# A change to a kernel

A Trainium2 kernel in raw Bass. Each change is traced through the code before it is run; then its result is given, and at the end why.

## The inputs

The reference program's inputs, by name, type and shape:

~~~text
L0_attn_x: float32 [1, 1024, 256]
L0_attn_w_qkv: float32 [256, 768]
L0_attn_w_out: float32 [256, 256]
L0_attn_decay_param: float32 [16]
L0_ffn_router_w: float32 [8, 256]
L0_ffn_w_gate_up: float32 [8, 256, 1024]
L0_ffn_w_down: float32 [8, 512, 256]
L0_ffn_shared_gate_up: float32 [256, 1024]
L0_ffn_shared_down: float32 [512, 256]
~~~

## The kernel

This version passes the check below. Parts that the changes do not touch are left out, as marked.

~~~python
from contextlib import ExitStack
import concourse.bass as bass
from concourse import mybir
ALU = mybir.AluOpType
ACT = mybir.ActivationFunctionType
AX = mybir.AxisListType
F32 = mybir.dt.float32
F32R = mybir.dt.float32r
BF16 = mybir.dt.bfloat16
I32 = mybir.dt.int32
P = 128
HEADS = 16
EPS_LN = 1e-5
EPS_DEN = 1e-6
SLOTS = 144
HS = SLOTS // 2
WARM = 14
def build(nc, x, w_qkv, w_out, decay_param, router_w, w_gate_up, w_down, shared_gate_up, shared_down, out):
    _, T, D = x.shape
    E, _, F2 = w_gate_up.shape
    F = F2 // 2
    NT = T // P
    KC = D // P
    FC = F // P
    NH = T // 512
    TH = NT // NH
    HC = HEADS // KC
    HD = D // HEADS
    TILES = (T + E * (SLOTS - 1)) // SLOTS
    STEPS = (T - 1) // SLOTS
    ROWS = (TILES + 2) * SLOTS
    x_rows = x.rearrange("a (i p) d -> p (a i) d", p=P)
    out_rows = out.rearrange("a (i p) d -> p (a i) d", p=P)
    sorted_rows = nc.dram_tensor("sorted_rows", (ROWS, D), F32, kind="Internal").ap()
    rden_rows = nc.dram_tensor("rden_rows", (NT * D, P), F32, kind="Internal").ap()
    with ExitStack() as ctx:
        def sb(name, shape, dt):
            return ctx.enter_context(nc.sbuf_tensor(name, shape, dt))
        def sem(name):
            return ctx.enter_context(nc.semaphore(name))
        ident = sb("ident", [P, P], F32)
        before = sb("before", [P, P], BF16)
        ones = sb("ones", [P, P], BF16)
        nothing = sb("nothing", [P, P], BF16)
# ... lines 45 to 47 left out
        spread = sb("spread", [HEADS, KC, P], F32)
# ... lines 49 to 54 left out
        ZK = 16
        ZW = ROWS * D // P // ZK
        zeros = sb("zeros", [P, ZW], F32)
        x_sb = sb("x_sb", [P, NT, D], F32)
        xn = sb("xn", [P, NT, D], F32)
        bn = sb("bn", [P, NT, 6], F32)
        mv = sb("mv", [P, NT, 2], F32)
# ... lines 62 to 65 left out
        rstd = sb("rstd", [P, NT], F32)
        shift = sb("shift", [P, NT], F32)
        xT_hi = sb("xT_hi", [P, KC, T], F32R)
        xT_lo = sb("xT_lo", [P, KC, T], F32R)
        router = sb("router", [E, D], F32)
        rT = sb("rT", [P, KC, 2, E], F32R)
# ... lines 72 to 89 left out
        wqkv = sb("wqkv", [P, KC, 3 * D], F32)
        wqkv_hi = sb("wqkv_hi", [P, KC, 3 * D], F32R)
        wqkv_lo = sb("wqkv_lo", [P, KC, 3 * D], F32R)
# ... lines 93 to 96 left out
        dec_h = sb("dec_h", [HEADS, 1], F32)
        decay = sb("decay", [P, KC], F32)
# ... lines 99 to 120 left out
        early = wqkv[:, :, :].rearrange("p c n -> p (c n)")
        xg = early[0:HS, 0:2 * D].rearrange("p (j d) -> p j d", j=2)
        xgT = k_sb[:, 0:KC * SLOTS].rearrange("p (c s) -> p c s", c=KC)
        hr = early[:, 2 * D:2 * D + FC * SLOTS].rearrange("p (f s) -> p f s", f=FC)
        lrow = early[0:2 * E, 0:T].rearrange("p (n t) -> p n t", n=NH)
        second_hi = wqkv_hi[:, :, :].rearrange("p c n -> p (c n)")
        second_lo = wqkv_lo[:, :, :].rearrange("p c n -> p (c n)")
        sdn_hi = second_hi[:, 0:FC * D].rearrange("p (f d) -> p f d", f=FC)
# ... lines 129 to 136 left out
        ps = ctx.enter_context(nc.psum_tensor("ps", [P, 8, 512], F32))
        ROUTE = 6
        logit_ps = ps[:, 7, 0:NT * 2 * E].rearrange("p (i h e) -> p e i h", h=2, e=E)
        rank_ps = ps[:, ROUTE, 128:128 + NT * E]
        count_ps = ps[:, ROUTE, 192:192 + NT * E]
        s_x = [sem(f"s_x{n}") for n in range(2 * NH)]
        s_router = sem("s_router")
        s_dec = sem("s_dec")
        s_wqkv = sem("s_wqkv")
        s_wout = sem("s_wout")
        s_sgu = sem("s_sgu")
        s_sdn = sem("s_sdn")
# ... lines 149 to 154 left out
        s_rstd = sem("s_rstd")
        s_xn = sem("s_xn")
        s_xna = sem("s_xna")
        s_xT = sem("s_xT")
        s_rT = sem("s_rT")
        s_rhi = sem("s_rhi")
        s_rlo = sem("s_rlo")
        s_xhi = sem("s_xhi")
        s_xlo = sem("s_xlo")
        s_lrow = sem("s_lrow")
        s_lcopy = sem("s_lcopy")
        s_logit = sem("s_logit")
        s_top = sem("s_top")
        s_gexp = sem("s_gexp")
# ... lines 169 to 171 left out
        s_plan = sem("s_plan")
        s_xs = sem("s_xs")
        s_scatter = sem("s_scatter")
        s_whk = sem("s_whk")
        s_whi = sem("s_whi")
        s_wlo = sem("s_wlo")
        s_dece = sem("s_dece")
        s_dech = sem("s_dech")
        s_decp = sem("s_decp")
        s_qkv = sem("s_qkv")
        s_er = sem("s_er")
        s_kv = sem("s_kv")
        s_q = sem("s_q")
# ... lines 185 to 223 left out
        s_dve = sem("s_dve")
# ... lines 225 to 227 left out
        gate_bank = [4, 0, 2, 4] + [2, 0, 4, 2]
        def three(o, w_hi, w_lo, m_hi, m_lo, start, stop):
            nc.tensor.matmul(o, w_hi, m_hi, start=start, stop=False)
            nc.tensor.matmul(o, w_hi, m_lo, start=False, stop=False)
            return nc.tensor.matmul(o, w_lo, m_hi, start=False, stop=stop)
        @block.sync
        def _(sp):
            for n in range(2 * NH):
                two = slice(2 * n, 2 * n + 2)
                sp.dma_start(x_sb[:, two, :], x_rows[:, two, :]).then_inc(s_x[n], 16)
            sp.dma_start(router[:, :], router_w).then_inc(s_router, 16)
            sp.dma_start(dec_in[:, :], decay_param.rearrange("(h o) -> h o", o=1)).then_inc(s_dec, 16)
            sp.dma_start(wqkv[:, :, :], w_qkv.rearrange("(c p) n -> p c n", p=P)).then_inc(s_wqkv, 16)
            sp.wait_ge(s_wqkv, 16)
            sp.dma_start(sgu[:, :, :], shared_gate_up.rearrange("(c p) n -> p c n", p=P)).then_inc(s_sgu, 16)
            sp.wait_ge(s_const, 1)
            sp.dma_start(sorted_rows.rearrange("r d -> (r d)").rearrange("(p k w) -> p k w", p=P, k=ZK),
                         zeros[:, :].unsqueeze(1).broadcast_to([P, ZK, ZW])).then_inc(s_zero, 16)
            sp.dma_start(sdn[:, :, :], shared_down.rearrange("(c p) n -> p c n", p=P)).then_inc(s_sdn, 16)
            sp.dma_start(wout[:, :, :], w_out.rearrange("(c p) n -> p c n", p=P)).then_inc(s_wout, 16)
            for e in range(2):
                sp.dma_start(gu[e][:, :, :], gu_dram[e]).then_inc(s_gu[e], 16)
                sp.dma_start(dn[e][:, :, :], dn_dram[e]).then_inc(s_dn[e], 16)
            def refill(i, p):
                done = sp.value_load(plan[0:1, bass.ds(2 * i + p, 1)], min_val=1, max_val=TILES)
                sp.wait_ge(s_gup, 2 * done)
                sp.dma_start(gu[p][:, :, :], gu_dram[bass.ds(2 * i + (p + 2), 1)].rearrange("e p c n -> p (e c) n")).then_inc(s_gu[p], 16)
                sp.wait_ge(s_down, done)
                sp.dma_start(dn[p][:, :, :], dn_dram[bass.ds(2 * i + (p + 2), 1)].rearrange("e p c n -> p (e c) n")).then_inc(s_dn[p], 16)
            sp.wait_ge(s_scatter, 16 * NT)
            sp.wait_ge(s_wlo, 3)
            sp.dma_start(xg, sorted_rows[SLOTS:2 * SLOTS, :].rearrange("(j p) d -> p j d", p=HS)).then_inc(s_xg0, 16)
            sp.wait_ge(s_rdTc, 1)
            sp.dma_start(rden_rows.rearrange("(q d) t -> q d t", d=HD), rdT[:, :].unsqueeze(1).broadcast_to([NT * HEADS, HD, P])).then_inc(s_rdram, 16)
            sp.wait_ge(s_plan, 1)
            with sp.Fori(0, E // 2 - 1) as i:
                for p in range(2):
                    refill(i, p)
            sp.wait_ge(s_rdram, 16)
            for c in range(KC):
                sp.dma_start(rspread[:, c, :].rearrange("p (i t) -> p i t", i=NT),
                             rden_rows.rearrange("(i c p) t -> c p i t", c=KC, p=P)[c]).then_inc(s_spread, 16)
            for i in range(NT):
                sp.wait_ge(s_fin, i + 1)
                sp.dma_start(out_rows[:, i, :], x_sb[:, i, :]).then_inc(s_out, 16)
            sp.wait_ge(s_out, 16 * NT)
        @block.gpsimd
        def _(pool):
            pool.memset(eps[:, :], EPS_LN)
            pool.memset(zeros[:, :], 0.0).then_inc(s_const, 1)
            pool.memset(ident[:, :], 0.0).then_inc(s_const, 1)
            pool.memset(ones[:, :], 1.0).then_inc(s_const, 1)
            pool.memset(nothing[:, :], 0.0)
            pool.memset(head_of[:, :], 1.0).then_inc(s_const, 1)
            pool.memset(spread[:, :, :], 1.0).then_inc(s_const, 1)
            pool.wait_ge(s_const, 5)
            pool.affine_select(out=ident[:, :], in_=ident[:, :], compare_op=ALU.not_equal, fill=1.0,
# ... lines 285 to 305 left out
            pool.tensor_copy(em[:, :], em_int[:, :]).then_inc(s_const, 1)
            pool.tensor_copy(steps[:, :, 1:], steps_int[:, :, 1:]).then_inc(s_const, 1)
            pool.memset(steps[:, :, 0:1], -1.0).then_inc(s_const, 1)
            for k, j in enumerate((1, 2, 0)):
                if k == 0:
                    pool.wait_ge(s_whk, 1)
                else:
                    pool.wait_ge(s_whi, k)
                cols = slice(j * D, (j + 1) * D)
                pool.tensor_tensor(wqkv_lo[:, :, cols], wqkv[:, :, cols], wqkv_hi[:, :, cols].bitcast(F32), ALU.subtract).then_inc(s_wlo, 1)
            def sgu_low(c):
                for h in range(2):
                    pool.wait_ge(s_shi, 2 * c + (h + 1))
                    cols = slice(h * F, (h + 1) * F)
                    pool.tensor_tensor(sgu_lo[:, c, cols], sgu[:, c, cols], sgu_hi[:, c, cols].bitcast(F32), ALU.subtract).then_inc(s_slo, 1)
            sgu_low(0)
            pool.wait_ge(s_zero, 16)
# ... lines 323 to 327 left out
            pool.wait_ge(s_qmin, 1)
            pool.tensor_tensor(q_sb[:, c, n * 512:(n + 1) * 512], ez[:, 1, :], rz[:, 1, :], ALU.add).then_inc(s_q, 1)
            sgu_low(1)
            pool.wait_ge(s_slot, 1)
            for i in range(NT):
                pool.wait_ge(s_xs, i + 1)
                pool.indirect_dma_start(sorted_rows, bass.IndirectOffsetOnAxis(ap=slot_row[:, i:i + 1], axis=0),
                                        xn[:, i, :], None).then_inc(s_scatter, 16)
            pool.wait_ge(s_q, 2 * NH)
            for c in range(KC):
                pool.tensor_tensor(kvsum[:, c, :], q_sb[:, c, :], kvsum[:, c, :], ALU.mult).then_inc(s_qkv_sum, 1)
            pool.wait_ge(s_plan, 1)
            total = pool.value_load(plan[0:1, E - 1:E], min_val=E, max_val=TILES)
# ... lines 341 to 347 left out
            pool.wait_ge(s_phi, 2)
            pool.tensor_tensor(wout_lo, wout[:, :, :], wout_hi.bitcast(F32), ALU.subtract).then_inc(s_plo, 1)
            pool.wait_ge(s_ystore, 16 * total + 32)
            pool.sem_inc(s_stored, 1)
# ... lines 352 to 358 left out
        @block.scalar
        def _(act):
            A = nc.scalar.activation
            def norm(n):
                act.wait_ge(s_rstd, n + 1)
                for i in (n * TH + 2, n * TH + 3):
                    A(xn[:, i, :], x_sb[:, i, :], ACT.Identity, scale=rstd[:, i:i + 1], bias=shift[:, i:i + 1]).then_inc(s_xna, 1)
            def x_hi(n):
                act.wait_ge(s_xT, TH * (n + 1))
                for c in range(KC):
                    A(xT_hi[:, c, n * 512:(n + 1) * 512], ps[:, 4 + c, :], ACT.Copy).then_inc(s_xhi, 1)
            act.wait_ge(s_const, 1)
            A(root_eps[:, :], eps[:, :], ACT.Sqrt)
            act.wait_ge(s_var, 1)
            A(sd[:, 0:TH], mv[:, 0:TH, 1], ACT.Sqrt, bias=eps[:, 0:1]).then_inc(s_sd, 1)
            norm(0)
            act.wait_ge(s_rT, 1)
            A(rT[:, :, 0, :], ps[:, 7, 0:KC * E].rearrange("p (c e) -> p c e", e=E), ACT.Copy).then_inc(s_rhi, 1)
            x_hi(0)
            act.wait_ge(s_wqkv, 16)
            for j in (2, 0):
                A(wqkv_hi[:, :, j * D:(j + 1) * D], wqkv[:, :, j * D:(j + 1) * D], ACT.Copy).then_inc(s_whi, 1)
            act.wait_ge(s_var, 2)
            A(sd[:, TH:NT], mv[:, TH:NT, 1], ACT.Sqrt, bias=eps[:, 0:1]).then_inc(s_sd, 1)
            norm(1)
            act.wait_ge(s_dec, 16)
            A(dec_e[:, :], dec_in[:, :], ACT.Exp, scale=-1.0).then_inc(s_dece, 1)
            def scale_tokens(tiles):
                act.wait_ge(s_xT, NT)
                act.wait_ge(s_slot, 1)
                for i in tiles:
                    A(xn[:, i, :], xn[:, i, :], ACT.Identity, scale=gate[:, i:i + 1]).then_inc(s_xs, 1)
            for a in range(2 * NH):
                if a == 2:
                    act.wait_ge(s_top, 1)
                    A(gexp[:, :], top[:, :], ACT.Exp, scale=-1.0).then_inc(s_gexp, 1)
                for j, t in ((0, 3 * a), (1, 3 * a + 2)):
                    act.wait_ge(s_qkv, t + 1)
                    if a >= 1:
                        act.wait_ge((s_kv, s_q)[j], a)
                    A(ez[:, j, :], ps[:, t % 4, :], ACT.Exp)
                    A(rz[:, j, :], ps[:, t % 4, :], ACT.Relu).then_inc(s_er, 1)
                    if t == 0:
                        x_hi(1)
                    if t == 3:
                        act.wait_ge(s_wlo, 3)
                        act.wait_ge(s_lrow, NH)
                        A(lrow[:, 1, :], ps[0:2 * E, ROUTE, :], ACT.Copy).then_inc(s_lcopy, 1)
                    if t in (8, 9):
                        scale_tokens({8: range(0, 3), 9: range(3, NT)}[t])
                if a < KC:
                    act.wait_ge(s_sgu, 16)
                    for h in range(2):
                        A(sgu_hi[:, a, h * F:(h + 1) * F], sgu[:, a, h * F:(h + 1) * F], ACT.Copy).then_inc(s_shi, 1)
            def sorted_copy(done, bank):
                act.wait_ge(s_xgT, done)
                A(xgT, ps[:, bank, 0:KC * SLOTS].rearrange("p (c s) -> p c s", c=KC), ACT.Copy).then_inc(s_xgc, 1)
            def shared_silu(n):
                for f in range(FC + 1):
# ... lines 418 to 423 left out
                    if n == 0 and f == FC - 1:
                        act.wait_ge(s_sdn, 16)
                        A(sdn_hi, sdn[:, :, :], ACT.Copy).then_inc(s_phi, 1)
                        act.wait_ge(s_wout, 16)
                        A(wout_hi, wout[:, :, :], ACT.Copy).then_inc(s_phi, 1)
                    if n == 1 and f < KC:
                        act.wait_ge(s_att, f + 1)
                        A(att_hi[:, f, :], kvsum[:, f, :], ACT.Copy).then_inc(s_atth, 1)
                    if n == 0 and f == FC:
                        sorted_copy(1, 7)
                        act.wait_ge(s_rdT, 1)
                        A(rdT[:, :], ps[:, ROUTE, 0:P], ACT.Copy).then_inc(s_rdTc, 1)
                    if f >= 1:
                        act.wait_ge(s_sh, k)
                        A(hT_hi[n][:, f - 1, :], h_sb[:, (k - 1) % 2, :], ACT.Copy).then_inc(s_shh, 1)
            act.wait_ge(s_wlo, 3)
            shared_silu(0)
            act.wait_ge(s_q, 2 * NH)
            act.wait_ge(s_plan, 1)
            total = act.value_load(plan[0:1, E - 1:E], min_val=E, max_val=TILES)
            with act.Fori(0, total) as t:
# ... lines 445 to 448 left out
                act.wait_ge(s_down, t + 1)
                A(yT[:, :, :], ps[:, 5:7, 0:SLOTS], ACT.Copy).then_inc(s_yT, 1)
            shared_silu(1)
        @block.vector
        def _(dve):
            steps_done = [0]
            def mark(ins):
                steps_done[0] += 1
                ins.then_inc(s_dve, 1)
                return steps_done[0]
            def need(step):
                dve.wait_ge(s_dve, step)
            def link(ins):
                need(mark(ins))
            V = nc.vector
            def statistics(i):
                if i % 2 == 0:
                    dve.wait_ge(s_x[i // 2], 16)
                return V.bn_stats(bn[:, i, :], x_sb[:, i, :])
            def variances(n):
                for i in range(n * TH, (n + 1) * TH):
                    ins = V.bn_aggr(mv[:, i, :], bn[:, i, :])
                ins.then_inc(s_var, 1)
                dve.wait_ge(s_var, n + 1)
                h = slice(n * TH, (n + 1) * TH)
                V.tensor_scalar(ve[:, h], mv[:, h, 1], EPS_LN, None, ALU.add)
            def normalise(n):
                h = slice(n * TH, (n + 1) * TH)
                dve.wait_ge(s_sd, n + 1)
                link(V.reciprocal(rs[:, h], sd[:, h]))
                link(V.scalar_tensor_tensor(rt[:, h], rs[:, h], -0.5, rs[:, h], ALU.mult, ALU.mult))
                link(V.tensor_tensor(rt[:, h], rt[:, h], ve[:, h], ALU.mult))
                link(V.scalar_tensor_tensor(rstd[:, h], rt[:, h], 1.5, rs[:, h], ALU.add, ALU.mult))
                V.scalar_tensor_tensor(shift[:, h], mv[:, h, 0], -1.0, rstd[:, h], ALU.mult, ALU.mult).then_inc(s_rstd, 1)
                for i in (n * TH, n * TH + 1):
                    V.tensor_scalar(xn[:, i, :], x_sb[:, i, :], mv[:, i, 0:1], rstd[:, i:i + 1], ALU.subtract, ALU.mult).then_inc(s_xn, 1)
            def x_lo(n):
                cols = slice(n * 512, (n + 1) * 512)
                for c in range(KC):
                    dve.wait_ge(s_xhi, 2 * n + c + 1)
                    V.tensor_tensor(xT_lo[:, c, cols], ps[:, 4 + c, :], xT_hi[:, c, cols].bitcast(F32), ALU.subtract).then_inc(s_xlo, 1)
            em_b = em[:, :].unsqueeze(2).broadcast_to([P, E, NT])
            flat = "p e i -> p (e i)"
            def choose():
                dve.wait_ge(s_logit, 1)
                link(V.tensor_reduce(logits[:, :, :], logit_ps, AX.X, ALU.add))
                V.tensor_reduce(top[:, :], logits[:, :, :].rearrange("p e i -> p i e"), AX.X, ALU.max).then_inc(s_top, 1)
                dve.wait_ge(s_top, 1)
                link(V.tensor_tensor(is_top[:, :, :], logits[:, :, :], top[:, :].unsqueeze(1).broadcast_to([P, E, NT]), ALU.is_equal))
                dve.wait_ge(s_const, 19)
                link(V.tensor_tensor(cand[:, :, :], is_top[:, :, :], em_b, ALU.mult))
                link(V.tensor_reduce(first[:, :], cand[:, :, :].rearrange("p e i -> p i e"), AX.X, ALU.min))
                V.tensor_tensor(chosen[:, :, :], em_b, first[:, :].unsqueeze(1).broadcast_to([P, E, NT]), ALU.is_equal).then_inc(s_chosen, 1)
            def place():
                dve.wait_ge(s_rank, 1)
# ... lines 504 to 524 left out
            link(ins)
            variances(0)
            normalise(0)
            dve.wait_ge(s_wqkv, 16)
            V.tensor_copy(wqkv_hi[:, :, D:2 * D], wqkv[:, :, D:2 * D]).then_inc(s_whk, 1)
            dve.wait_ge(s_rhi, 1)
            V.tensor_tensor(rT[:, :, 1, :], ps[:, 7, 0:KC * E].rearrange("p (c e) -> p c e", e=E),
                            rT[:, :, 0, :].bitcast(F32), ALU.subtract).then_inc(s_rlo, 1)
            statistics(TH)
            statistics(TH + 1)
            x_lo(0)
            statistics(TH + 2)
            link(statistics(TH + 3))
            variances(1)
            normalise(1)
            dve.wait_ge(s_wlo, 3)
            dve.wait_ge(s_lrow, 1)
            V.tensor_copy(lrow[:, 0, :], ps[0:2 * E, ROUTE, :]).then_inc(s_lcopy, 1)
            dve.wait_ge(s_dece, 1)
            link(V.tensor_scalar(dec_1[:, :], dec_e[:, :], 1.0, None, ALU.add))
            V.reciprocal(dec_h[:, :], dec_1[:, :]).then_inc(s_dech, 1)
            for a in range(2 * NH):
                n, c = a // 2, a % 2
# ... lines 548 to 550 left out
                link(V.scalar_tensor_tensor(k_sb[:, :], ez[:, 0, :], 1.0, rz[:, 0, :], ALU.min, ALU.add))
                dve.wait_ge(s_qkv, 3 * a + 2)
                V.tensor_tensor(kv_sb[:, :], k_sb[:, :], ps[:, (3 * a + 1) % 4, :], ALU.mult).then_inc(s_kv, 1)
                if a == 0:
                    x_lo(1)
                    dve.wait_ge(s_decp, 1)
                    link(V.tensor_copy(decay[:, :], ps[:, 7, 64:64 + KC]))
                if a == 1:
                    choose()
                V.tensor_tensor_scan(ksum[:, c, cols], rate, k_sb[:, :], ksum[:, c, n * 512 - 1:n * 512] if n else 0.0, ALU.mult, ALU.add)
# ... lines 561 to 564 left out
                if a != 1:
                    dve.wait_ge(s_er, 2 * a + 2)
                    V.scalar_tensor_tensor(q_sb[:, c, cols], ez[:, 1, :], 1.0, rz[:, 1, :], ALU.min, ALU.add).then_inc(s_q, 1)
            def q_ksum(c, n):
                cols = slice(n * 512, (n + 1) * 512)
                V.tensor_tensor(ksum[:, c, cols], q_sb[:, c, cols], ksum[:, c, cols], ALU.mult).then_inc(s_qk, 1)
            def shared_hidden(n, f):
                k = n * FC + f
                if f < FC:
                    dve.wait_ge(s_ss, k + 1)
                    dve.wait_ge(s_sg, 2 * k + 2)
                    if k >= 2:
                        dve.wait_ge(s_shl, k - 1)
                    V.tensor_tensor(h_sb[:, k % 2, :], silu_sb[n][:, k % 2, :], ps[:, gate_bank[k] + 1, :], ALU.mult).then_inc(s_sh, 1)
                if f >= 1:
                    dve.wait_ge(s_shh, k)
                    V.tensor_tensor(hT_lo[n][:, f - 1, :], h_sb[:, (k - 1) % 2, :], hT_hi[n][:, f - 1, :].bitcast(F32), ALU.subtract).then_inc(s_shl, 1)
            dve.wait_ge(s_slo, 4)
            dve.wait_ge(s_q, 2 * NH)
            for c in range(KC):
                q_ksum(c, 0)
# ... lines 586 to 595 left out
            dve.wait_ge(s_phi, 2)
            V.tensor_tensor(sdn_lo, sdn[:, :, :], sdn_hi.bitcast(F32), ALU.subtract).then_inc(s_plo, 1)
            def rows_copy(t):
                dve.wait_ge(s_yback, t + 1)
                dve.wait_ge(s_ystore, 16 * t + 16)
                V.tensor_copy(yrow[:, :, :].rearrange("p j d -> p (j d)"), ps[0:HS, 7, :]).then_inc(s_yrow, 1)
            dve.wait_ge(s_plan, 1)
            total = dve.value_load(plan[0:1, E - 1:E], min_val=E, max_val=TILES)
            with dve.Fori(0, total) as t:
                for h in range(2):
                    dve.wait_ge(s_silu, 2 * t + (h + 1))
                    V.tensor_tensor(hr[:, 2 * h:2 * h + 2, :].rearrange("p f s -> p (f s)"), act_sb[:, h, 0:2 * SLOTS],
                                    ps[:, 2 * h + 1, 0:2 * SLOTS], ALU.mult).then_inc(s_hr, 1)
                    if h == 0:
                        rows_copy(t)
# ... lines 611 to 613 left out
            for c in range(KC):
                V.tensor_tensor(kvsum[:, c, :], kvsum[:, c, :], rspread[:, c, :], ALU.mult).then_inc(s_att, 1)
            for f in range(FC + 1):
                shared_hidden(1, f)
                if f < KC:
                    dve.wait_ge(s_atth, f + 1)
                    V.tensor_tensor(att_lo[:, f, :], kvsum[:, f, :], att_hi[:, f, :].bitcast(F32), ALU.subtract).then_inc(s_attl, 1)
            for i in range(TH):
                dve.wait_ge(s_acc, i + 1)
                V.tensor_tensor(x_sb[:, i, :], x_sb[:, i, :], ps[:, 4 + i, 0:D], ALU.add).then_inc(s_sum, 1)
            dve.wait_ge(s_gather, 16 * NT)
            for i in range(NT):
                if i < TH:
                    dve.wait_ge(s_sum, i + 1)
                V.tensor_tensor(x_sb[:, i, :], x_sb[:, i, :], y_tok[:, i, :], ALU.add).then_inc(s_fin if i < TH else s_sum, 1)
            for i in range(TH, NT):
                dve.wait_ge(s_acc, i + 1)
                dve.wait_ge(s_sum, i + 1)
                V.tensor_tensor(x_sb[:, i, :], x_sb[:, i, :], ps[:, 4 + i % TH, 0:D], ALU.add).then_inc(s_fin, 1)
        @block.tensor
        def _(pe):
            mm = nc.tensor.matmul
            tr = nc.tensor.transpose
            def transpose_tokens(n):
                for j in range(TH):
                    i = n * TH + j
                    if j < 2:
                        pe.wait_ge(s_xn, 2 * n + j + 1)
                    else:
                        pe.wait_ge(s_xna, 2 * n + j - 1)
                    if n and j == 0:
                        pe.wait_ge(s_xlo, 2)
                    for c in range(KC):
                        ins = tr(ps[:, 4 + c, j * P:(j + 1) * P], xn[:, i, c * P:(c + 1) * P], ident[:, :])
                    ins.then_inc(s_xT, 1)
            def router_logits(n):
                pe.wait_ge(s_rlo, 1)
                pe.wait_ge(s_xlo, 2 * n + 2)
                if n:
                    pe.wait_ge(s_lcopy, 1)
                cols = slice(n * 512, (n + 1) * 512)
                both = ps[0:2 * E, ROUTE, :]
                mm(both, rT[:, 0, :, :].rearrange("p h e -> p (h e)"), xT_hi[:, 0, cols], start=True, stop=False)
                for c in range(KC):
                    mm(both[0:E, :], rT[:, c, 0, :], xT_lo[:, c, cols], start=False, stop=False, skip_group_check=True)
                mm(both, rT[:, 1, :, :].rearrange("p h e -> p (h e)"), xT_hi[:, 1, cols], start=False, stop=True).then_inc(s_lrow, 1)
            def transpose_logits():
                pe.wait_ge(s_q, 1)
                pe.wait_ge(s_lcopy, NH)
                for i in range(NT):
                    n, j = i // TH, i % TH
                    ins = tr(ps[:, 7, i * 2 * E:(i + 1) * 2 * E], lrow[:, n, j * P:(j + 1) * P], ident[0:2 * E, 0:2 * E])
                ins.then_inc(s_logit, 1)
            def ranks():
                pe.wait_ge(s_chosen, 1)
                pick = chosen[:, :, :].rearrange("p e i -> p (e i)")
                mm(rank_ps, before[:, :], pick, start=True, stop=True)
                mm(count_ps, ones[:, :], pick, start=True, stop=True).then_inc(s_rank, 1)
            def qkv_tile(t):
                a, j = t // 3, (1, 2, 0)[t % 3]
                n, c = a // 2, a % 2
                if t == 0:
                    pe.wait_ge(s_whk, 1)
                else:
                    if t < 3:
                        pe.wait_ge(s_whi, t)
                    pe.wait_ge(s_xlo, 2 * n + 2)
                if t >= 4:
                    u = t - 4
                    if u % 3 == 1:
                        pe.wait_ge(s_kv, u // 3 + 1)
                    else:
                        pe.wait_ge(s_er, 2 * (u // 3) + (1 if u % 3 == 0 else 2))
                rows = slice(n * 512, (n + 1) * 512)
                cols = slice(j * D + c * P, j * D + (c + 1) * P)
                o = ps[:, t % 4, :]
                def hi_hi():
                    for kc in range(KC):
                        if t == 0:
                            pe.wait_ge(s_xhi, kc + 1)
                        mm(o, wqkv_hi[:, kc, cols], xT_hi[:, kc, rows], start=(kc == 0), stop=False)
                def hi_lo(last):
                    for kc in range(KC):
                        if t == 0:
                            pe.wait_ge(s_xlo, kc + 1)
                        ins = mm(o, wqkv_hi[:, kc, cols], xT_lo[:, kc, rows], start=False, stop=last and kc == KC - 1)
                    return ins
                def lo_hi(last):
                    if t < 3:
                        pe.wait_ge(s_wlo, t + 1)
                    for kc in range(KC):
                        ins = mm(o, wqkv_lo[:, kc, cols], xT_hi[:, kc, rows], start=False, stop=last and kc == KC - 1)
                    return ins
                hi_hi()
                if t == 0:
                    lo_hi(False)
                    ins = hi_lo(True)
                else:
                    hi_lo(False)
                    ins = lo_hi(True)
                ins.then_inc(s_qkv, 1)
            def shared_tile(n, f, u, total=None):
                k = n * FC + f
                if k == 0:
                    pe.wait_ge(s_slo, 3 + u)
                if k == 1 and u == 0:
                    pe.wait_ge(s_er, 4 * NH - 1)
                if k == 2 and u == 0:
                    pe.wait_ge(s_er, 4 * NH)
                    pe.wait_ge(s_kv, 2 * NH)
                if f == 3:
                    pe.wait_ge((s_ss, s_sh)[u], k - 2)
                if k == 6 and u == 0:
                    pe.wait_ge(s_xgc, total + 1)
                    pe.wait_ge(s_yT, total + 1)
                for kc in range(KC):
                    if (k, u, kc) == (FC - 1, 1, 1):
                        transpose_sorted(7, s_xg0, 16)
                    col = u * F + f * P
                    ins = three(ps[:, gate_bank[k] + u, :], sgu_hi[:, kc, col:col + P], sgu_lo[:, kc, col:col + P],
                                xT_hi[:, kc, n * 512:(n + 1) * 512], xT_lo[:, kc, n * 512:(n + 1) * 512], kc == 0, kc == KC - 1)
                ins.then_inc(s_sg, 1)
            def denominators(tiles):
                pe.wait_ge(s_qk, KC * (max(tiles) // TH + 1))
                for i in tiles:
                    for c in range(KC):
                        col = i * HEADS + c * HC
                        ins = mm(ps[:, ROUTE, col:col + HC], ksum[:, c, i * P:(i + 1) * P], head_of[:, :], start=True, stop=True)
                return ins
            def transpose_sorted(bank, s_load, loaded):
                pe.wait_ge(s_load, loaded)
                for c in range(KC):
                    for j in range(2):
                        col = c * SLOTS + j * HS
                        ins = tr(ps[:, bank, col:col + HS], xg[:, j, c * P:(c + 1) * P], ident[0:HS, 0:HS])
                ins.then_inc(s_xgT, 1)
            def transpose_back(copied):
                pe.wait_ge(s_yT, copied)
                for c in range(KC):
                    for j in range(2):
                        ins = tr(ps[0:HS, 7, j * D + c * P:j * D + (c + 1) * P], yT[:, c, j * HS:(j + 1) * HS], ident[:, :])
                ins.then_inc(s_yback, 1)
            pe.wait_ge(s_const, 3)
            with pe.Fori(0, WARM) as _i:
                mm(ps[:, 0, :], ones[:, :], ones[:, :].unsqueeze(1).broadcast_to([P, 4, P]), start=True, stop=True)
            pe.wait_ge(s_const, 11)
            pe.wait_ge(s_router, 16)
            for c in range(KC):
                ins = tr(ps[:, 7, c * E:(c + 1) * E], router[:, c * P:(c + 1) * P], ident[0:E, 0:E])
            ins.then_inc(s_rT, 1)
            transpose_tokens(0)
            for t in range(3):
                qkv_tile(t)
            router_logits(0)
            qkv_tile(3)
            transpose_tokens(1)
            pe.wait_ge(s_dech, 1)
            for c in range(KC):
                ins = mm(ps[:, 7, 64 + c:65 + c], spread[:, c, :], dec_h[:, :], start=True, stop=True)
            ins.then_inc(s_decp, 1)
            qkv_tile(4)
            qkv_tile(5)
            router_logits(1)
            qkv_tile(6)
            transpose_logits()
            qkv_tile(7)
            qkv_tile(8)
            ranks()
            for t in range(9, 11):
                qkv_tile(t)
            ends = []
            def read_end():
                e = len(ends)
                ends.append(pe.value_load(plan[0:1, e:e + 1], min_val=e + 1, max_val=TILES))
# ... lines 788 to 799 left out
            pe.wait_ge(s_rden, 1)
            tr(ps[:, ROUTE, 0:P], rden[:, :], ident[:, :]).then_inc(s_rdT, 1)
            pe.wait_ge(s_sh, FC - 1)
            for e in range(E):
# ... lines 804 to 838 left out
            def finish(n):
                for i in range(n * TH, (n + 1) * TH):
                    j = i % TH
                    if n:
                        pe.wait_ge(s_sum, i - TH + 1)
                    rows = slice(j * P, (j + 1) * P)
                    o = ps[:, 4 + j, 0:D]
# ... lines 846 to 860 left out
_INS = ['L0_attn_x', 'L0_attn_w_qkv', 'L0_attn_w_out', 'L0_attn_decay_param', 'L0_ffn_router_w', 'L0_ffn_w_gate_up',
        'L0_ffn_w_down', 'L0_ffn_shared_gate_up', 'L0_ffn_shared_down']
_OUTS = [((1, 1024, 256), 'float32')]
def kernel(**inputs):
# ... lines 865 to 870 left out
    for name in _INS:
        a = _np.ascontiguousarray(inputs[name])
        arrays[f"in_{name}_dram"] = a
        args.append(nc.dram_tensor(f"in_{name}_dram", a.shape, _mybir.dt.from_np(a.dtype), kind="ExternalInput").ap())
    for i, (shape, dtype) in enumerate(_OUTS):
        dt = _mybir.dt.from_np(_np.dtype(dtype))
        args.append(nc.dram_tensor(f"out_{i}_dram", shape, dt, kind="ExternalOutput").ap())
# ... lines 878 to 881 left out
~~~

## The check

Each version is built for the chip and then run in the instruction-level simulator with its race detector on. The run must end, and the outputs must be finite and agree with the reference within bounds. A version can fail by a data race, a semaphore race, a deadlock, NaN or inf, wrong values, a read of memory that it has not written, or a refusal by the build. The simulator fills memory that was never written with NaN and refuses most reads of bytes that still belong to an earlier tile. The race detector takes semaphore waits and drains, with what follows from them, as order. Queue order serves between TensorE's matmuls and transposes, except in the row-tile case below; on another engine it does not order a compute instruction's write after an earlier compute instruction's read, whatever the distance. It also counts as data races, when nothing orders them, two engines on one PSUM bank and 32-partition quadrant, reads included; two matmuls from different row tiles of one tiling mode into one bank and quadrant; and two Pool instructions in which different Q7 cores both read or both write the same 16 partitions, the cores being counted from each operand's start partition. A wait on an engine's compute instruction covers its earlier compute instructions. Most reads of SBUF or PSUM bytes last written under another tensor's name are refused, padding included.

## Change 1, to the kernel above

~~~diff
--- before.py
+++ after.py
@@ -122,7 +122,6 @@
         xg = early[0:HS, 0:2 * D].rearrange("p (j d) -> p j d", j=2)
         xgT = k_sb[:, 0:KC * SLOTS].rearrange("p (c s) -> p c s", c=KC)
         hr = early[:, 2 * D:2 * D + FC * SLOTS].rearrange("p (f s) -> p f s", f=FC)
-        lrow = early[0:2 * E, 0:T].rearrange("p (n t) -> p n t", n=NH)
         second_hi = wqkv_hi[:, :, :].rearrange("p c n -> p (c n)")
         second_lo = wqkv_lo[:, :, :].rearrange("p c n -> p (c n)")
         sdn_hi = second_hi[:, 0:FC * D].rearrange("p (f d) -> p f d", f=FC)
@@ -137,12 +136,14 @@
         ps = ctx.enter_context(nc.psum_tensor("ps", [P, 8, 512], F32))
         ROUTE = 6
         logit_ps = ps[:, 7, 0:NT * 2 * E].rearrange("p (i h e) -> p e i h", h=2, e=E)
+        rT_ps = ps[:, 7, 256:256 + KC * E].rearrange("p (c e) -> p c e", e=E)
+        decay_ps = ps[:, ROUTE, 320:320 + KC]
         rank_ps = ps[:, ROUTE, 128:128 + NT * E]
         count_ps = ps[:, ROUTE, 192:192 + NT * E]
         s_x = [sem(f"s_x{n}") for n in range(2 * NH)]
         s_router = sem("s_router")
         s_dec = sem("s_dec")
-        s_wqkv = sem("s_wqkv")
+        s_wqkv = [sem(f"s_wqkv{j}") for j in range(3)]
         s_wout = sem("s_wout")
         s_sgu = sem("s_sgu")
         s_sdn = sem("s_sdn")
@@ -155,14 +156,13 @@
         s_rstd = sem("s_rstd")
         s_xn = sem("s_xn")
         s_xna = sem("s_xna")
+        s_xnp = sem("s_xnp")
         s_xT = sem("s_xT")
         s_rT = sem("s_rT")
         s_rhi = sem("s_rhi")
         s_rlo = sem("s_rlo")
-        s_xhi = sem("s_xhi")
+        s_xhi = [sem(f"s_xhi{c}") for c in range(KC)]
         s_xlo = sem("s_xlo")
-        s_lrow = sem("s_lrow")
-        s_lcopy = sem("s_lcopy")
         s_logit = sem("s_logit")
         s_top = sem("s_top")
         s_gexp = sem("s_gexp")
@@ -172,7 +172,6 @@
         s_plan = sem("s_plan")
         s_xs = sem("s_xs")
         s_scatter = sem("s_scatter")
-        s_whk = sem("s_whk")
         s_whi = sem("s_whi")
         s_wlo = sem("s_wlo")
         s_dece = sem("s_dece")
@@ -237,8 +236,7 @@
                 sp.dma_start(x_sb[:, two, :], x_rows[:, two, :]).then_inc(s_x[n], 16)
             sp.dma_start(router[:, :], router_w).then_inc(s_router, 16)
             sp.dma_start(dec_in[:, :], decay_param.rearrange("(h o) -> h o", o=1)).then_inc(s_dec, 16)
-            sp.dma_start(wqkv[:, :, :], w_qkv.rearrange("(c p) n -> p c n", p=P)).then_inc(s_wqkv, 16)
-            sp.wait_ge(s_wqkv, 16)
+            sp.wait_ge(s_wqkv[2], 16)
             sp.dma_start(sgu[:, :, :], shared_gate_up.rearrange("(c p) n -> p c n", p=P)).then_inc(s_sgu, 16)
             sp.wait_ge(s_const, 1)
             sp.dma_start(sorted_rows.rearrange("r d -> (r d)").rearrange("(p k w) -> p k w", p=P, k=ZK),
@@ -306,13 +304,22 @@
             pool.tensor_copy(em[:, :], em_int[:, :]).then_inc(s_const, 1)
             pool.tensor_copy(steps[:, :, 1:], steps_int[:, :, 1:]).then_inc(s_const, 1)
             pool.memset(steps[:, :, 0:1], -1.0).then_inc(s_const, 1)
-            for k, j in enumerate((1, 2, 0)):
-                if k == 0:
-                    pool.wait_ge(s_whk, 1)
-                else:
-                    pool.wait_ge(s_whi, k)
+            def w_hi(j):
                 cols = slice(j * D, (j + 1) * D)
+                pool.wait_ge(s_wqkv[j], 16)
+                pool.tensor_copy(wqkv_hi[:, :, cols], wqkv[:, :, cols]).then_inc(s_whi, 1)
+            def w_lo(k, j):
+                cols = slice(j * D, (j + 1) * D)
+                pool.wait_ge(s_whi, k)
                 pool.tensor_tensor(wqkv_lo[:, :, cols], wqkv[:, :, cols], wqkv_hi[:, :, cols].bitcast(F32), ALU.subtract).then_inc(s_wlo, 1)
+            w_hi(1)
+            pool.wait_ge(s_rstd, 1)
+            pool.tensor_scalar(xn[:, TH - 1, :], x_sb[:, TH - 1, :], mv[:, TH - 1, 0:1], rstd[:, TH - 1:TH], ALU.subtract, ALU.mult).then_inc(s_xnp, 1)
+            w_lo(1, 1)
+            w_hi(2)
+            w_lo(2, 2)
+            w_hi(0)
+            w_lo(3, 0)
             def sgu_low(c):
                 for h in range(2):
                     pool.wait_ge(s_shi, 2 * c + (h + 1))
@@ -359,28 +366,27 @@
         @block.scalar
         def _(act):
             A = nc.scalar.activation
-            def norm(n):
-                act.wait_ge(s_rstd, n + 1)
-                for i in (n * TH + 2, n * TH + 3):
-                    A(xn[:, i, :], x_sb[:, i, :], ACT.Identity, scale=rstd[:, i:i + 1], bias=shift[:, i:i + 1]).then_inc(s_xna, 1)
             def x_hi(n):
                 act.wait_ge(s_xT, TH * (n + 1))
-                for c in range(KC):
-                    A(xT_hi[:, c, n * 512:(n + 1) * 512], ps[:, 4 + c, :], ACT.Copy).then_inc(s_xhi, 1)
+                A(xT_hi[:, 0, n * 512:(n + 1) * 512], ps[:, 4, :], ACT.Copy).then_inc(s_xhi[0], 1)
+            w_qkv_p = w_qkv.rearrange("(c p) n -> p c n", p=P)
+            for j in (1, 2, 0):
+                cols = slice(j * D, (j + 1) * D)
+                act.dma_start(wqkv[:, :, cols], w_qkv_p[:, :, cols]).then_inc(s_wqkv[j], 16)
             act.wait_ge(s_const, 1)
             A(root_eps[:, :], eps[:, :], ACT.Sqrt)
             act.wait_ge(s_var, 1)
             A(sd[:, 0:TH], mv[:, 0:TH, 1], ACT.Sqrt, bias=eps[:, 0:1]).then_inc(s_sd, 1)
-            norm(0)
+            act.wait_ge(s_rstd, 1)
+            A(xn[:, 2, :], x_sb[:, 2, :], ACT.Identity, scale=rstd[:, 2:3], bias=shift[:, 2:3]).then_inc(s_xna, 1)
             act.wait_ge(s_rT, 1)
-            A(rT[:, :, 0, :], ps[:, 7, 0:KC * E].rearrange("p (c e) -> p c e", e=E), ACT.Copy).then_inc(s_rhi, 1)
+            A(rT[:, :, 0, :], rT_ps, ACT.Copy).then_inc(s_rhi, 1)
             x_hi(0)
-            act.wait_ge(s_wqkv, 16)
-            for j in (2, 0):
-                A(wqkv_hi[:, :, j * D:(j + 1) * D], wqkv[:, :, j * D:(j + 1) * D], ACT.Copy).then_inc(s_whi, 1)
             act.wait_ge(s_var, 2)
             A(sd[:, TH:NT], mv[:, TH:NT, 1], ACT.Sqrt, bias=eps[:, 0:1]).then_inc(s_sd, 1)
-            norm(1)
+            act.wait_ge(s_rstd, 2)
+            for i in (TH + 2, TH + 3):
+                A(xn[:, i, :], x_sb[:, i, :], ACT.Identity, scale=rstd[:, i:i + 1], bias=shift[:, i:i + 1]).then_inc(s_xna, 1)
             act.wait_ge(s_dec, 16)
             A(dec_e[:, :], dec_in[:, :], ACT.Exp, scale=-1.0).then_inc(s_dece, 1)
             def scale_tokens(tiles):
@@ -400,10 +406,6 @@
                     A(rz[:, j, :], ps[:, t % 4, :], ACT.Relu).then_inc(s_er, 1)
                     if t == 0:
                         x_hi(1)
-                    if t == 3:
-                        act.wait_ge(s_wlo, 3)
-                        act.wait_ge(s_lrow, NH)
-                        A(lrow[:, 1, :], ps[0:2 * E, ROUTE, :], ACT.Copy).then_inc(s_lcopy, 1)
                     if t in (8, 9):
                         scale_tokens({8: range(0, 3), 9: range(3, NT)}[t])
                 if a < KC:
@@ -482,11 +484,13 @@
                 V.scalar_tensor_tensor(shift[:, h], mv[:, h, 0], -1.0, rstd[:, h], ALU.mult, ALU.mult).then_inc(s_rstd, 1)
                 for i in (n * TH, n * TH + 1):
                     V.tensor_scalar(xn[:, i, :], x_sb[:, i, :], mv[:, i, 0:1], rstd[:, i:i + 1], ALU.subtract, ALU.mult).then_inc(s_xn, 1)
-            def x_lo(n):
+            def x_hi(n):
+                dve.wait_ge(s_xT, TH * (n + 1))
+                V.tensor_copy(xT_hi[:, 1, n * 512:(n + 1) * 512], ps[:, 5, :]).then_inc(s_xhi[1], 1)
+            def x_lo(n, c):
                 cols = slice(n * 512, (n + 1) * 512)
-                for c in range(KC):
-                    dve.wait_ge(s_xhi, 2 * n + c + 1)
-                    V.tensor_tensor(xT_lo[:, c, cols], ps[:, 4 + c, :], xT_hi[:, c, cols].bitcast(F32), ALU.subtract).then_inc(s_xlo, 1)
+                dve.wait_ge(s_xhi[c], n + 1)
+                V.tensor_tensor(xT_lo[:, c, cols], ps[:, 4 + c, :], xT_hi[:, c, cols].bitcast(F32), ALU.subtract).then_inc(s_xlo, 1)
             em_b = em[:, :].unsqueeze(2).broadcast_to([P, E, NT])
             flat = "p e i -> p (e i)"
             def choose():
@@ -525,21 +529,20 @@
             link(ins)
             variances(0)
             normalise(0)
-            dve.wait_ge(s_wqkv, 16)
-            V.tensor_copy(wqkv_hi[:, :, D:2 * D], wqkv[:, :, D:2 * D]).then_inc(s_whk, 1)
-            dve.wait_ge(s_rhi, 1)
-            V.tensor_tensor(rT[:, :, 1, :], ps[:, 7, 0:KC * E].rearrange("p (c e) -> p c e", e=E),
-                            rT[:, :, 0, :].bitcast(F32), ALU.subtract).then_inc(s_rlo, 1)
             statistics(TH)
             statistics(TH + 1)
-            x_lo(0)
+            x_hi(0)
             statistics(TH + 2)
             link(statistics(TH + 3))
+            dve.wait_ge(s_rhi, 1)
+            V.tensor_tensor(rT[:, :, 1, :], rT_ps, rT[:, :, 0, :].bitcast(F32), ALU.subtract).then_inc(s_rlo, 1)
             variances(1)
+            x_lo(0, 0)
             normalise(1)
-            dve.wait_ge(s_wlo, 3)
-            dve.wait_ge(s_lrow, 1)
-            V.tensor_copy(lrow[:, 0, :], ps[0:2 * E, ROUTE, :]).then_inc(s_lcopy, 1)
+            x_lo(0, 1)
+            x_hi(1)
+            x_lo(1, 0)
+            x_lo(1, 1)
             dve.wait_ge(s_dece, 1)
             link(V.tensor_scalar(dec_1[:, :], dec_e[:, :], 1.0, None, ALU.add))
             V.reciprocal(dec_h[:, :], dec_1[:, :]).then_inc(s_dech, 1)
@@ -552,9 +555,8 @@
                 dve.wait_ge(s_qkv, 3 * a + 2)
                 V.tensor_tensor(kv_sb[:, :], k_sb[:, :], ps[:, (3 * a + 1) % 4, :], ALU.mult).then_inc(s_kv, 1)
                 if a == 0:
-                    x_lo(1)
                     dve.wait_ge(s_decp, 1)
-                    link(V.tensor_copy(decay[:, :], ps[:, 7, 64:64 + KC]))
+                    link(V.tensor_copy(decay[:, :], decay_ps))
                 if a == 1:
                     choose()
                 V.tensor_tensor_scan(ksum[:, c, cols], rate, k_sb[:, :], ksum[:, c, n * 512 - 1:n * 512] if n else 0.0, ALU.mult, ALU.add)
@@ -639,8 +641,10 @@
                     i = n * TH + j
                     if j < 2:
                         pe.wait_ge(s_xn, 2 * n + j + 1)
+                    elif i == TH - 1:
+                        pe.wait_ge(s_xnp, 1)
                     else:
-                        pe.wait_ge(s_xna, 2 * n + j - 1)
+                        pe.wait_ge(s_xna, (1, j)[n])
                     if n and j == 0:
                         pe.wait_ge(s_xlo, 2)
                     for c in range(KC):
@@ -649,34 +653,28 @@
             def router_logits(n):
                 pe.wait_ge(s_rlo, 1)
                 pe.wait_ge(s_xlo, 2 * n + 2)
+                for i in range(n * TH, (n + 1) * TH):
+                    rows = slice(i * P, (i + 1) * P)
+                    both = ps[:, 7, i * 2 * E:(i + 1) * 2 * E]
+                    def hi(c):
+                        return mm(both, xT_hi[:, c, rows], rT[:, c, :, :].rearrange("p h e -> p (h e)"), start=(c == 0), stop=(c == KC - 1))
+                    hi(0)
+                    for c in range(KC):
+                        mm(both[:, 0:E], xT_lo[:, c, rows], rT[:, c, 0, :], start=False, stop=False, skip_group_check=True)
+                    ins = hi(1)
                 if n:
-                    pe.wait_ge(s_lcopy, 1)
-                cols = slice(n * 512, (n + 1) * 512)
-                both = ps[0:2 * E, ROUTE, :]
-                mm(both, rT[:, 0, :, :].rearrange("p h e -> p (h e)"), xT_hi[:, 0, cols], start=True, stop=False)
-                for c in range(KC):
-                    mm(both[0:E, :], rT[:, c, 0, :], xT_lo[:, c, cols], start=False, stop=False, skip_group_check=True)
-                mm(both, rT[:, 1, :, :].rearrange("p h e -> p (h e)"), xT_hi[:, 1, cols], start=False, stop=True).then_inc(s_lrow, 1)
-            def transpose_logits():
-                pe.wait_ge(s_q, 1)
-                pe.wait_ge(s_lcopy, NH)
-                for i in range(NT):
-                    n, j = i // TH, i % TH
-                    ins = tr(ps[:, 7, i * 2 * E:(i + 1) * 2 * E], lrow[:, n, j * P:(j + 1) * P], ident[0:2 * E, 0:2 * E])
-                ins.then_inc(s_logit, 1)
+                    ins.then_inc(s_logit, 1)
             def ranks():
                 pe.wait_ge(s_chosen, 1)
                 pick = chosen[:, :, :].rearrange("p e i -> p (e i)")
                 mm(rank_ps, before[:, :], pick, start=True, stop=True)
                 mm(count_ps, ones[:, :], pick, start=True, stop=True).then_inc(s_rank, 1)
-            def qkv_tile(t):
+            def qkv_parts(t):
                 a, j = t // 3, (1, 2, 0)[t % 3]
                 n, c = a // 2, a % 2
-                if t == 0:
-                    pe.wait_ge(s_whk, 1)
+                if t < 3:
+                    pe.wait_ge(s_whi, t + 1)
                 else:
-                    if t < 3:
-                        pe.wait_ge(s_whi, t)
                     pe.wait_ge(s_xlo, 2 * n + 2)
                 if t >= 4:
                     u = t - 4
@@ -690,28 +688,36 @@
                 def hi_hi():
                     for kc in range(KC):
                         if t == 0:
-                            pe.wait_ge(s_xhi, kc + 1)
+                            pe.wait_ge(s_xhi[kc], 1)
                         mm(o, wqkv_hi[:, kc, cols], xT_hi[:, kc, rows], start=(kc == 0), stop=False)
-                def hi_lo(last):
-                    for kc in range(KC):
-                        if t == 0:
-                            pe.wait_ge(s_xlo, kc + 1)
-                        ins = mm(o, wqkv_hi[:, kc, cols], xT_lo[:, kc, rows], start=False, stop=last and kc == KC - 1)
-                    return ins
-                def lo_hi(last):
+                def lo_hi():
                     if t < 3:
                         pe.wait_ge(s_wlo, t + 1)
                     for kc in range(KC):
-                        ins = mm(o, wqkv_lo[:, kc, cols], xT_hi[:, kc, rows], start=False, stop=last and kc == KC - 1)
-                    return ins
+                        mm(o, wqkv_lo[:, kc, cols], xT_hi[:, kc, rows], start=False, stop=False)
+                def hi_lo(kc):
+                    if t < 3:
+                        pe.wait_ge(s_xlo, kc + 1)
+                    return mm(o, wqkv_hi[:, kc, cols], xT_lo[:, kc, rows], start=False, stop=(kc == KC - 1))
+                return hi_hi, lo_hi, hi_lo
+            def qkv_tile(t):
+                hi_hi, lo_hi, hi_lo = qkv_parts(t)
                 hi_hi()
-                if t == 0:
-                    lo_hi(False)
-                    ins = hi_lo(True)
-                else:
-                    hi_lo(False)
-                    ins = lo_hi(True)
-                ins.then_inc(s_qkv, 1)
+                lo_hi()
+                hi_lo(0)
+                hi_lo(1).then_inc(s_qkv, 1)
+            def qkv_first():
+                parts = []
+                for t in range(3):
+                    parts.append(qkv_parts(t))
+                    hi_hi, lo_hi, _ = parts[t]
+                    hi_hi()
+                    lo_hi()
+                for kc in range(KC):
+                    for t in range(3):
+                        ins = parts[t][2](kc)
+                        if kc == KC - 1:
+                            ins.then_inc(s_qkv, 1)
             def shared_tile(n, f, u, total=None):
                 k = n * FC + f
                 if k == 0:
@@ -754,30 +760,29 @@
                         ins = tr(ps[0:HS, 7, j * D + c * P:j * D + (c + 1) * P], yT[:, c, j * HS:(j + 1) * HS], ident[:, :])
                 ins.then_inc(s_yback, 1)
             pe.wait_ge(s_const, 3)
-            with pe.Fori(0, WARM) as _i:
-                mm(ps[:, 0, :], ones[:, :], ones[:, :].unsqueeze(1).broadcast_to([P, 4, P]), start=True, stop=True)
+            def keep_busy(k):
+                with pe.Fori(0, k) as _i:
+                    mm(ps[:, 0, :], ones[:, :], ones[:, :].unsqueeze(1).broadcast_to([P, 4, P]), start=True, stop=True)
+            keep_busy(WARM)
             pe.wait_ge(s_const, 11)
             pe.wait_ge(s_router, 16)
             for c in range(KC):
-                ins = tr(ps[:, 7, c * E:(c + 1) * E], router[:, c * P:(c + 1) * P], ident[0:E, 0:E])
+                ins = tr(rT_ps[:, c, :], router[:, c * P:(c + 1) * P], ident[0:E, 0:E])
             ins.then_inc(s_rT, 1)
             transpose_tokens(0)
-            for t in range(3):
-                qkv_tile(t)
+            keep_busy(3)
+            qkv_first()
             router_logits(0)
+            transpose_tokens(1)
             qkv_tile(3)
-            transpose_tokens(1)
             pe.wait_ge(s_dech, 1)
             for c in range(KC):
-                ins = mm(ps[:, 7, 64 + c:65 + c], spread[:, c, :], dec_h[:, :], start=True, stop=True)
+                ins = mm(decay_ps[:, c:c + 1], spread[:, c, :], dec_h[:, :], start=True, stop=True)
             ins.then_inc(s_decp, 1)
             qkv_tile(4)
-            qkv_tile(5)
             router_logits(1)
-            qkv_tile(6)
-            transpose_logits()
-            qkv_tile(7)
-            qkv_tile(8)
+            for t in range(5, 9):
+                qkv_tile(t)
             ranks()
             for t in range(9, 11):
                 qkv_tile(t)
~~~

### Trace

1. Hunks in order.
   - The `lrow` view of wqkv goes.
   - `rT_ps` is bank 7 columns 256 up; `decay_ps` is bank 6 columns 320 up.
   - `s_wqkv` becomes three semaphores and `s_xhi` two; `s_xnp` is new; `s_lrow`, `s_lcopy` and `s_whk` go.
   - The wqkv load moves from SP to three ACT DMAs.
   - Pool makes all of wqkv_hi and normalises xn tile 3.
   - ACT keeps x_hi for chunk 0; DVE gets chunk 1.
   - DVE order: statistics, x_hi(0), rT low, variances(1), x_lo(0,0), normalise(1), x_lo(0,1), x_hi(1), x_lo(1,0), x_lo(1,1).
   - PE computes logits token-major straight into bank 7, interleaves the first three qkv tiles, and adds `keep_busy(3)`.

2. Sizes. T=1024, D=256, so NT=8, KC=2, NH=2, TH=4. `rank_ps` at 128 and `count_ps` at 192 imply NT*E at most 64, so E is at most 8. Logits then fill bank 7 columns 0 to at most 127, and `rT_ps` 256 to at most 271. In bank 6, `count_ps` ends by 256, below `decay_ps` at 320-321.

3. wqkv loads. Each `act.dma_start(wqkv[:, :, cols], ...)` has its own semaphore, so no wait of 16 can be met by another load. Pool's `w_hi(j)` waits `s_wqkv[j]` at 16. SP waits only `s_wqkv[2]`, for pacing; it reads nothing from wqkv.

4. Pool sequence. `w_hi(1)` makes s_whi 1 and `w_lo(1,1)` waits 1; `w_hi(2)` makes 2 and `w_lo(2,2)` waits 2; `w_hi(0)` makes 3 and `w_lo(3,0)` waits 3. Every same-engine read after write is held by a wait. All operands start at partition 0 in SBUF, so no cores are crossed. The copy casts F32 to F32R in an F32R tensor; Pool already writes F32R in wqkv_lo.

5. Pool's tile 3. Are `mv`, `rstd` and x_sb ready? `s_rstd` 1 rides on `shift`, after the linked rstd write; DVE had waited s_var for mv and s_x[1] for x_sb tiles 2 and 3. Both pointer scalars are F32. (x-mean)*rstd equals the form ACT used. PE waits `s_xnp` 1 before that transpose, and later `scale_tokens` waits s_xT at NT, so ACT's overwrite is after Pool's write.

6. s_xna counts. ACT increments for tiles 2, 6, 7. PE waits 1 for tile 2; with n=1, `(1, j)[n]` gives 2 for tile 6 and 3 for tile 7. These agree.

7. Banks 4 and 5, first half. PE's fourth s_xT releases ACT on bank 4 and DVE on bank 5. `x_lo(0, 0)` waits s_xhi[0] 1, so ACT has left bank 4 when DVE reads it. `x_lo(0, 1)` waits s_xhi[1] 1, DVE's own write. PE's `transpose_tokens(1)` waits s_xlo 2, covering both readers and, through DVE's wait, ACT's read. Second half: x_hi(1) on both engines waits s_xT 8, and `x_lo(1, 0)` waits s_xhi[0] 2. Shared tile k=0 reuses banks 4 and 5 after PE has waited s_xlo 4.

8. Does the longer DVE prefix deadlock? x_hi(0) needs s_xT 4, which needs s_xn 2 (normalise(0), earlier), s_xna 1 and s_xnp 1; none of these needs DVE again. normalise(1) waits s_sd 2: ACT reaches it after x_hi(0), with s_var 2 issued before. DVE x_hi(1) needs s_xT 8. Before it PE does qkv_first (s_whi 3, s_wlo 3, s_xlo 2) and router_logits(0) (s_rlo 1, s_xlo 2), all produced earlier; then s_xn 4 and s_xna 3 from normalise(1). `x_lo(1,0)` needs ACT x_hi(1), behind `s_qkv` 1 and `s_er`'s pair at t=0. s_qkv 1 comes from qkv_first, before transpose_tokens(1), so there is no cycle.

9. Onward. PE's qkv_tile(3) needs s_xlo 2. `s_dech` follows x_lo(1,1) and ACT's s_dece, which ACT issues before its loop. DVE a=0 then waits s_decp, which PE gives before tile 4. Tile 4 wants s_er 1. router_logits(1) wants s_xlo 4, already given. DVE a=1 wants s_qkv 5, tile 4, and then `s_logit` 1 from router_logits(1), which waits nothing from choose(). Tile 5 wants s_kv 1, tile 6 s_er 2, tile 7 s_er 3, tile 8 s_kv 2, and that s_kv 2 comes before choose(). ranks() waits s_chosen. No cycle appears here.

10. Bank 7 collisions. PE writes rT_ps; ACT reads after s_rT; DVE reads after s_rhi; PE's next bank 7 write is behind `s_rlo`. From then on only PE touches it until choose(), which waits s_logit on the last matmul. The two halves of logits have nothing between them that reads bank 7, since decay now sits in bank 6.

11. Bank 6. DVE copies `decay_ps` while PE runs tile 4 (bank 0) and router_logits(1) (bank 7). PE's next bank 6 write is ranks(), after s_chosen, which DVE reaches later. The removed `s_q` 1 wait guarded the old bank 7 decay; nothing remaining needs it.

12. Logit accumulation. For each i, `hi(0)` has start=True and clears the written-bits of the whole bank, but the Trainium skill's PSUM page says only bits go, not data, and each earlier tile's group is already finished. Then two xT_lo products add to columns 0:E and hi(1) adds to all 2E. Products: h=0 gets hi·hi + lo·hi, h=1 gets hi·lo. This matches `"p (i h e) -> p e i h"` and the removed transposed form. Stationary is [128,128], moving [128,2E], output [128,2E]; shapes fit.

13. qkv_first. Groups in banks 0, 1, 2 are open at once, in different banks, each with one start and with stop at kc=1. s_qkv rises for t=0, 1, 2 in order. `parts[t][2](kc)` uses each call's own closure, so cols and o are not late-bound. keep_busy(3) writes bank 0 before tile 0's start=True, on the same engine and from row 0; nobody reads it. Inside router_logits, `hi` is called within its own iteration.

14. Removed s_wlo waits and aliases of wqkv. xg's DMA still waits s_wlo 3. hr is written by DVE after `dve.wait_ge(s_slo, 4)`, whose Pool increments come after the w_lo reads. sdn_hi over wqkv_hi is written by ACT after `act.wait_ge(s_wlo, 3)`, which also covers Pool's new w_hi writes; the PE readers' wait is in partly omitted shared_silu, and that side is unaltered. No reader of lrow is printed any more.

15. DVE hazards in the new order. `link(statistics(TH + 3))` covers all bn writes ahead of variances(1). `ve` is written before the normalise(1) links and read only after two of them. rs and rt columns TH:NT are disjoint from the first half's.

16. Forecast: no fault found. The riskiest access is DVE reading bank 4 in x_lo beside ACT's x_hi read and PE's next transposes; `dve.wait_ge(s_xhi[c], n + 1)` and `pe.wait_ge(s_xlo, 2)` close it. Residual risk lies in omitted lines and in F32R handling by Pool's copy. The version is expected to pass.

Verdict before the run: it passes the check (chance of passing: 87 in 100).

### Result

The version passed the check. It also gave the right result on a Trainium2 chip.

## Why change 1 passed

A near version failed with a data race:

~~~text
PsumBankConflict: PSUM bank conflict (core 0): DVE READ(ps) and the earlier PE WRITE(ps) both use PSUM bank 7, partitions 0-31, and nothing orders them: the earlier instruction is PE instruction #96 and engine DVE is only synchronized with PE instructions through #77.
Prior Instruction I-931 :  PE Matmult out=[dt.float32@ps_set+3696:[[4096, 128], [1, 16]]] in=[dt.float32r@rT_set:[[32, 128], [1, 16]], dt.float32r@xT_hi_set+896:[[2048, 128], [1, 128]]] start_tensor_calc=True stop_tensor_calc=False tile_size=(128, 128) tile_position=(0, 0) 
[cut]
~~~

From that version to this one:

~~~diff
--- before.py
+++ after.py
@@ -138,5 +138,5 @@
         logit_ps = ps[:, 7, 0:NT * 2 * E].rearrange("p (i h e) -> p e i h", h=2, e=E)
         rT_ps = ps[:, 7, 256:256 + KC * E].rearrange("p (c e) -> p c e", e=E)
-        decay_ps = ps[:, 7, 320:320 + KC]
+        decay_ps = ps[:, ROUTE, 320:320 + KC]
         rank_ps = ps[:, ROUTE, 128:128 + NT * E]
         count_ps = ps[:, ROUTE, 192:192 + NT * E]
~~~

The tightest place is the decay broadcast. PE writes `decay_ps`, gives `s_decp`, and runs on into `qkv_tile(4)` and `router_logits(1)`. DVE copies `decay_ps` in its a=0 pass. Tile 4 waits only `s_xlo` 2, met long before, and `s_er` 1, which ACT raises. The second logits waits, `s_rlo` 1 and `s_xlo` 4, are both met before DVE reaches the copy, so nothing holds PE back.

The line that keeps this right is `decay_ps = ps[:, ROUTE, 320:320 + KC]`: the copy reads bank 6, while the logits go to bank 7. PE's next bank 6 write is in `ranks()`, behind `s_chosen`, which DVE raises later.

The near version had `ps[:, 7, 320:320 + KC]`. Its message names a PE write at `ps_set+3696`; bank 7 starts at 3584, so this is column 112, which is i=7 with 2E=16: a start matmul of the second logits half. DVE was synchronized with PE only through #77, and the write is #96. The DVE instruction is cut off; it is likely the decay copy. Disjoint columns do not help. The PSUM skill page and the message count a conflict by bank and 32-partition quadrant. The old kernel also kept decay in bank 7, but `pe.wait_ge(s_q, 1)` in `transpose_logits` protected it there.

The trace in hindsight. Step 11 decided it: decay read from bank 6 while PE writes bank 7, next bank 6 write behind `s_chosen`, and the removed `s_q` 1 wait recognised as the old guard. Step 10 gives the other half. Recounted: logits in columns 0 to 127 for E=8, `rT_ps` 256 to 271, `s_xna` 1, 2, 3, and the waits of tiles 4 to 8 as stated. Step 16 ranked bank 4 as riskiest, whereas the near version's run shows a failure one line away at the decay bank. Step 14 rested partly on left-out `shared_silu`. The pass settles, for the simulator and for the chip run, the doubt about Pool's F32R copy.

To carry over. When a change removes a copy stage and its waits so that PE writes a PSUM bank directly, list every small value another engine still reads from that bank, and check that a wait after the read, or a different bank, separates it from PE's next write.
